# A change to a kernel

A Trainium2 kernel in Tile for eight cores. Each change is traced through the code before it is run; then its result is given, and at the end why.

## The inputs

From the reference program:

~~~python
kernel_name = 'mk_audio_tower_d1_tok_audfeat256_r4_86b171'
~~~

The reference program's inputs, by name, type and shape, before any split over the cores:

~~~text
x: bfloat16 [16, 750, 64]
L0_tok_score_proj: bfloat16 [64, 1]
L0_attn_qkv_w: bfloat16 [64, 192]
L0_attn_qkv_b: bfloat16 [192]
L0_attn_proj_w: bfloat16 [64, 64]
L0_attn_proj_b: bfloat16 [64]
L0_attn_rpb_table: bfloat16 [127, 8]
L0_ffn_Wq_pk: bfloat16 [64, 512]
L0_ffn_pk_keys: bfloat16 [2, 64, 8, 32]
L0_ffn_Wq: bfloat16 [64, 512]
L0_ffn_keys_table: bfloat16 [32768, 64]
L0_ffn_values_table: bfloat16 [32768, 64]
L0_ffn_Wo: bfloat16 [512, 64]
~~~

## The kernel

This version passes the check below.

~~~python
import numpy as np
import ml_dtypes
import concourse.bass as bass
import concourse.tile as tile
from concourse import mybir
F32 = mybir.dt.float32
BF = mybir.dt.bfloat16
I32 = mybir.dt.int32
U16 = mybir.dt.uint16
ALU = mybir.AluOpType
ACT = mybir.ActivationFunctionType
AX = mybir.AxisListType
NEG = -1.0e30
T = 125
NT = 375
KT = (124, 124, 127)
KS = (0, 124, 248)
PSUM = bass.MemoryType.PSUM
def input_shard_spec():
    return {"x": (("core_a", "core_b", "hbm"), None, None)}
def _consts():
    bf = ml_dtypes.bfloat16
    i = np.arange(128)
    lw = np.where(np.arange(1375)[None] - 625 < i[:, None], 0.5, -0.5)
    iota = np.tile(np.arange(NT, dtype=np.float32) - NT, (128, 1))
    i8 = np.tile(np.eye(8).reshape(1, 64), (128, 1))
    code = np.tile(np.arange(64, dtype=np.int32), (128, 1)).view(np.float32)
    jb = np.zeros((128, 127), np.float32)
    jb[:127] = np.eye(127)[::-1]
    cm = np.where(i[None, :T] <= i[:, None], 0.0, NEG)
    sel = np.zeros((128, 2, 128), np.float32)
    for h in range(2):
        sel[h, h] = -1.0
    rk = np.zeros((8, 16, 8, 8, 16), np.float32)
    for h in range(8):
        for k in range(16):
            rk[h, k, h, :, k] = 1.0
    bd = np.where((i[None, :] % 8) == (i // 16)[:, None], 0.0, NEG)
    return [
        [("idf", np.eye(128, dtype=np.float32))],
        [("lw", lw.astype(bf))],
        [("iota", iota)],
        [("idb", np.eye(128).astype(bf)), ("jb", jb.astype(bf)), ("i8", i8.astype(bf))],
        [("code", code)],
        [("cm", cm.astype(bf)), ("bd", bd.astype(bf)), ("sel", sel.reshape(128, 256).astype(bf))],
        [("rk", rk.reshape(128, 1024).astype(bf))],
    ]
def kernel(tc, ins, outs):
    nc = tc.nc
    V, S, P, G = nc.vector, nc.scalar, nc.tensor, nc.gpsimd
    x = ins["x"]
    out = outs[0]
    S.preload_act_table_set("natural_log_exp_and_others")
    from contextlib import ExitStack
    with ExitStack() as es:
        cp = es.enter_context(tc.tile_pool(name="const", bufs=1))
        wk = es.enter_context(tc.tile_pool(name="work", bufs=2))
        ps = es.enter_context(tc.tile_pool(name="ps", bufs=2, space=PSUM))
        psa = es.enter_context(tc.tile_pool(name="psa", bufs=1, space=PSUM))
        def bank(dt=F32, tag="bk", bufs=2):
            return ps.tile([128, 512 if dt == F32 else 1024], dt, name=tag, tag=tag, bufs=bufs)
        turn = [0]
        def bank_f(dt=F32):
            turn[0] += 1
            return bank(dt, "ba", 2) if turn[0] % 2 else bank(dt)
        def bank_c(dt=F32):
            return bank(dt, "bc", 2)
        def bank_a(dt=F32):
            return bank(dt, "ba", 2)
        def bank_r(dt=F32):
            return bank(dt, "br", 1)
        K = {}
        packs = _consts()
        def load_consts(i, eng):
            arr = np.concatenate([np.ascontiguousarray(v) for _, v in packs[i]], axis=1)
            dt = F32 if arr.dtype == np.float32 else BF
            d = nc.inline_tensor(arr, name=f"c_{i}")
            t = cp.tile(list(arr.shape), dt, name=f"k_{i}")
            eng.dma_start(out=t[:], in_=d[:, :])
            o = 0
            for name, v in packs[i]:
                K[name] = t[:, o:o + v.shape[1]]
                o += v.shape[1]
        xg = cp.tile([T, 2, 6, 66], BF, name="xg")
        xb = xg[:, :, :, 0:64]
        nc.sync.dma_start(out=xb[:, 0], in_=x[0].rearrange("(c p) f -> p c f", p=T))
        spb = cp.tile([T, 64], BF, name="spb")
        nc.sync.dma_start(out=spb[:], in_=ins["L0_tok_score_proj"].rearrange("f o -> (f o)").partition_broadcast(T))
        load_consts(0, nc.sync)
        load_consts(1, nc.sync)
        rp = ins["L0_attn_rpb_table"]
        padd = nc.dram_tensor("padd", [253, 8], BF)
        nc.sync.dma_start(out=padd[0:127, :], in_=rp[:, :])
        nc.sync.dma_start(out=padd[127:253, :], in_=rp[126:127, :].partition_broadcast(126).rearrange("p o h -> p (o h)"))
        rlb = cp.tile([127, 8], BF, name="rlb")
        nc.sync.dma_start(out=rlb[:], in_=rp[126:127, :].rearrange("o h -> (o h)").partition_broadcast(127))
        load_consts(2, nc.sync)
        wqkv = cp.tile([65, 192], BF, name="wqkv")
        nc.sync.dma_start(out=wqkv[0:64, :], in_=ins["L0_attn_qkv_w"][:, :])
        nc.sync.dma_start(out=wqkv[64:65, :], in_=ins["L0_attn_qkv_b"][:].unsqueeze(0))
        load_consts(3, nc.sync)
        kk = cp.tile([72, NT], BF, name="kk")
        V.memset(kk[64:72, :], -1.0)
        braw = wk.tile([127, 127, 8], BF, name="braw", tag="v", bufs=1)
        pa = padd[:, :]
        nc.sync.dma_start(out=braw[:].rearrange("p q h -> p (q h)"), in_=bass.AP(pa.tensor, 0, [[8, 127], [1, 1016]]))
        wpk = wk.tile([64, 512], BF, name="wpk", tag="s2", bufs=1)
        nc.sync.dma_start(out=wpk[:], in_=ins["L0_ffn_Wq_pk"][:, :])
        pkk = wk.tile([64, 2, 256], BF, name="pkk", tag="cd", bufs=1)
        nc.sync.dma_start(out=pkk[:], in_=ins["L0_ffn_pk_keys"].rearrange("p k h d -> k p (h d)"))
        wp = cp.tile([65, 64], BF, name="wp")
        nc.sync.dma_start(out=wp[0:64, :], in_=ins["L0_attn_proj_w"][:, :])
        nc.sync.dma_start(out=wp[64:65, :], in_=ins["L0_attn_proj_b"][:].unsqueeze(0))
        tab = cp.tile([128, 4, 4096], F32, name="tab")
        kt = ins["L0_ffn_keys_table"].rearrange("(h p c) d -> h p c d", h=8, p=128)
        vt = ins["L0_ffn_values_table"].rearrange("(h p c) d -> h p c d", h=8, p=128)
        raws = {}
        def table_dma(j):
            for f in range(4):
                raw = wk.tile([128, 8, 4, 64], BF, name="raw", tag="raw", bufs=5)
                cs = slice(f * 8, f * 8 + 8)
                src = (kt[2 * j], vt[2 * j], vt[2 * j + 1], kt[2 * j + 1])
                for i, r in enumerate(src):
                    nc.sync.dma_start(out=raw[:, :, i, :], in_=r[:, cs])
                raws[j, f] = raw
        table_dma(0)
        load_consts(4, nc.sync)
        load_consts(5, nc.sync)
        load_consts(6, nc.sync)
        idf, idb = K["idf"], K["idb"]
        nc.sync.dma_start(out=xb[:, 1], in_=x[1].rearrange("(c p) f -> p c f", p=T))
        wqf = cp.tile([64, 512], BF, name="wqf")
        nc.sync.dma_start(out=wqf[:], in_=ins["L0_ffn_Wq"][:, :])
        wo = cp.tile([128, 4, 64], BF, name="wo")
        nc.sync.dma_start(out=wo[:], in_=ins["L0_ffn_Wo"].rearrange("(c p) o -> p c o", p=128))
        table_dma(1)
        wqm = cp.tile([65, 576], BF, name="wqm")
        btr = cp.tile([127, 8, 127], BF, name="btr")
        bt1 = cp.tile([127, 8, T], BF, name="bt1")
        wpkT = cp.tile([128, 4, 64], BF, name="wpkT")
        pkT = cp.tile([128, 4, 64], BF, name="pkT")
        wc = cp.tile([64, 1024], BF, name="wc")
        def prep1():
            G.memset(wqm[:], 0.0)
            S.mul(wqm[:].rearrange("p (h e) -> p h e", e=72)[:, :, 0:8], wqkv[:, 0:64].rearrange("p (h e) -> p h e", e=8), 8 ** -0.5)
            G.memset(bt1[:], 0.0)
            bq = braw[:].rearrange("p q h -> p h q")
            G.tensor_tensor(btr[:], bq, rlb[:].unsqueeze(2).broadcast_to([127, 8, 127]), op=ALU.subtract)
            G.tensor_copy(bt1[:, :, 0:2], btr[:, :, T:127])
        def prep2():
            for src, dst in ((lambda q: wpk[:, q * 128:(q + 1) * 128], wpkT), (lambda q: pkk[:, q // 2, (q % 2) * 128:(q % 2) * 128 + 128], pkT)):
                b = bank_c(BF)
                for q in range(4):
                    P.transpose(b[:, q * 64:(q + 1) * 64], src(q), idb[0:64, 0:64])
                S.copy(dst[:], b[:, 0:256].rearrange("p (q c) -> p q c", q=4))
            wcv = wc[:].rearrange("c (q r k) -> c q r k", q=4, r=4)
            for r in range(4):
                b = bank_c()
                for q in range(4):
                    P.matmul(b[0:64, q * 64:(q + 1) * 64], wpkT[32 * r:32 * r + 32, q, :], pkT[32 * r:32 * r + 32, q, :], start=True, stop=True)
                S.copy(wcv[:, :, r, :], b[0:64, 0:256].rearrange("c (q k) -> c q k", q=4))
        def table_build(j):
            for f in range(4):
                rf = raws[j, f][:].rearrange("p c s d -> p (c s d)").bitcast(F32).rearrange("p (c w) -> p c w", w=128)
                for q in range(2):
                    b = bank_c()
                    for u in range(4):
                        ins = P.transpose(b[:, u * 128:(u + 1) * 128], rf[:, q * 4 + u, :], idf[:, :])
                        if j > 9 and u == 0:
                            tc.keep_in_program_order(ins)
                    o = tab[:, j, :].rearrange("p (a c) -> p c a", c=32)[:, f * 8 + q * 4:f * 8 + q * 4 + 4, :]
                    S.copy(o, b[:].rearrange("p (c a) -> p c a", c=4))
                    if q % 2:
                        yield
        def layernorm(src, dst, n):
            st = wk.tile([T, 3, 6], F32, name="st", tag="st")
            mv = wk.tile([T, 3, 2], F32, name="mv", tag="mv")
            for t in range(n):
                V.bn_stats(st[:, t, :], src[:, t, :])
                V.bn_aggr(mv[:, t, :], st[:, t, :])
            rs = wk.tile([T, 3], F32, name="rs", tag="rs")
            V.tensor_scalar(rs[:, 0:n], mv[:, 0:n, 1], 1e-5, None, op0=ALU.add)
            S.activation(rs[:, 0:n], rs[:, 0:n], ACT.Ln)
            S.activation(rs[:, 0:n], rs[:, 0:n], ACT.Exp, scale=-0.5)
            for t in range(n):
                V.tensor_scalar(dst[:, t, :], src[:, t, :], mv[:, t, 0:1], rs[:, t:t + 1], op0=ALU.subtract, op1=ALU.mult)
        def transpose_tok(src, dst):
            b = bank(BF)
            for t in range(3):
                P.transpose(b[0:64, t * 128:t * 128 + T], src[:, t, :], idb[0:T, 0:T])
            S.copy(dst.rearrange("c (t p) -> c t p", t=3), b[0:64, 0:384].rearrange("c (t p) -> c t p", t=3)[:, :, 0:T])
        h1 = [cp.tile([T, 3, 64], F32, name=f"h1_{b}") for b in range(2)]
        h2 = [cp.tile([T, 3, 64], F32, name=f"h2_{b}") for b in range(2)]
        h2T = [cp.tile([64, NT], BF, name=f"h2T_{b}") for b in range(2)]
        def token_select(b):
            pr = wk.tile([T, 6, 64], F32, name="pr", tag="fr", bufs=1)
            V.tensor_tensor(pr[:], xb[:, b], spb[:].unsqueeze(1).broadcast_to([T, 6, 64]), op=ALU.mult)
            sc = wk.tile([T, 6], F32, name="sc", tag="sc")
            V.tensor_reduce(sc[:], pr[:], axis=AX.X, op=ALU.add)
            sbs = []
            for a in range(2):
                sb = bank()
                for c in range(3):
                    P.matmul(sb[0:T, c * T:(c + 1) * T], sc[:, a * 3 + c:a * 3 + c + 1].broadcast_to([T, T]), idf[0:T, 0:T], start=True, stop=True)
                sbs.append(sb)
            ns = wk.tile([T, 6], F32, name="ns", tag="ns")
            V.tensor_scalar(ns[:], sc[:], -1.0, None, op0=ALU.mult)
            yield
            e = wk.tile([T, 6], F32, name="e", tag="gate")
            V.tensor_scalar(e[:], sc[:], -80.0, None, op0=ALU.max)
            S.activation(e[:], e[:], ACT.Exp, scale=-1.0)
            V.tensor_scalar(e[:], e[:], 1.0, None, op0=ALU.add)
            V.reciprocal(e[:], e[:])
            V.tensor_copy(xg[:, b, :, 64], e[:])
            V.tensor_tensor(xg[:, b, :, 65], e[:], xg[:, b, :, 64], op=ALU.subtract)
            yield
            rka = wk.tile([T, 2, 6], F32, name="rka", tag="rka")
            rkv = wk.tile([T, 2, 6], F32, name="rkv", tag="rkv")
            for ph in range(2):
                for c in range(6):
                    a = ph
                    ja = wk.tile([T, NT], BF, name="ja", tag="ja", bufs=2)
                    S.activation(ja[:], sbs[a][0:T, 0:NT], ACT.Sign, bias=ns[:, c:c + 1], accum_out=rka[:, a, c:c + 1])
                    a = 1 - ph
                    o = a * NT - c * T + 625
                    jv = wk.tile([T, NT], BF, name="jv", tag="jv", bufs=2)
                    V.scalar_tensor_tensor(jv[:], sbs[a][0:T, 0:NT], sc[:, c:c + 1], K["lw"][0:T, o:o + NT], op0=ALU.is_equal, op1=ALU.mult, accum_out=rkv[:, a, c:c + 1])
                    if c % 3 == 2:
                        yield
            r2 = wk.tile([T, 2, 6], F32, name="r2", tag="r2")
            V.tensor_tensor(r2[:, 0], rka[:, 0], rka[:, 1], op=ALU.add)
            V.tensor_tensor(r2[:, 1], rkv[:, 0], rkv[:, 1], op=ALU.add)
            rank = wk.tile([T, 6], F32, name="rank", tag="rank")
            V.scalar_tensor_tensor(rank[:], r2[:, 0], 0.5, r2[:, 1], op0=ALU.mult, op1=ALU.add)
            hp = bank()
            pms = [wk.tile([T, 3, NT], BF, name="pm", tag="eT", bufs=3) for _ in range(2)]
            for c in range(6):
                V.tensor_scalar(pms[c // 3][:, c % 3, :], K["iota"][0:T, :], rank[:, c:c + 1], None, op0=ALU.is_equal)
            yield
            for t in range(3):
                for c in range(6):
                    P.matmul(hp[0:T, t * 66:(t + 1) * 66], pms[c // 3][:, c % 3, t * T:(t + 1) * T], xg[:, b, c, :], start=(c == 0), stop=(c == 5))
            hv = hp[0:T, 0:198].rearrange("p (t f) -> p t f", t=3)
            gs = wk.tile([T, 3], F32, name="gs", tag="gs")
            V.tensor_reduce(gs[:], hv[:, :, 64:66], axis=AX.X, op=ALU.add)
            V.tensor_tensor(h1[b][:], hv[:, :, 0:64], gs[:].unsqueeze(2).broadcast_to([T, 3, 64]), op=ALU.mult)
            yield
        qas, vas = {}, {}
        hT = cp.tile([65, NT], BF, name="hT")
        V.memset(hT[64:65, :], 1.0)
        va = cp.tile([128, 3, 8, 9], BF, name="va")
        V.memset(va[:], 1.0)
        aTs = [cp.tile([65, T], BF, name=f"aT{i}") for i in range(2)]
        for i in range(2):
            V.memset(aTs[i][64:65, :], 1.0)
        def attn1_pre(b):
            hn = wk.tile([T, 3, 64], BF, name="hn", tag="hn", bufs=1)
            layernorm(h1[b], hn, 3)
            transpose_tok(hn, hT[0:64, :])
            yield
            pb = bank()
            P.matmul(pb[0:64, 0:NT], wqkv[:, 64:128], hT[:], start=True, stop=True)
            S.copy(kk[0:64, :], pb[0:64, 0:NT])
            yield
            pb = bank()
            for m in range(3):
                P.matmul(pb[0:KT[m], m * 64:(m + 1) * 64], hT[:, KS[m]:KS[m] + KT[m]], wqkv[:, 128:192], start=True, stop=True)
            for m in range(3):
                V.tensor_copy(va[0:KT[m], m, :, 0:8], pb[0:KT[m], m * 64:(m + 1) * 64].rearrange("p (h d) -> p h d", d=8))
            yield
        def attn1(b, t, pin=False):
            bk = bank_f if (b, t) == (0, 0) else bank
            bt = (btr[:, :, 0:T], bt1[:], None)[t]
            qm = wk.tile([72, 8, T], BF, name="qm", tag="qm", bufs=1)
            for g in range(2):
                pb = bk()
                for hh in range(4):
                    h = 4 * g + hh
                    ins = P.matmul(pb[0:64, hh * T:(hh + 1) * T], wqm[:, h * 64:(h + 1) * 64], hT[:, t * T:(t + 1) * T], start=True, stop=True)
                    if pin and h == 0:
                        tc.keep_in_program_order(ins)
                S.copy(qm[0:64, 4 * g:4 * g + 4, :].rearrange("p h t -> p (h t)"), pb[0:64, 0:4 * T])
            mx = wk.tile([T, 8], BF, name="mx", tag="mx")
            for h in range(8):
                sb = bk()
                o = sb[0:T, 0:NT]
                ql = qm[0:64, h, :]
                if t == 2:
                    P.matmul(o, ql, kk[0:64, :], start=True, stop=True)
                else:
                    P.matmul(o[:, 0:248], ql, kk[0:64, 0:248], start=True, stop=True)
                    P.matmul(o[:, 248:NT], ql, kk[0:64, 248:NT], start=True, stop=False)
                    P.matmul(o[:, 248:NT], bt[:, h, :], K["jb"][0:127, :], start=False, stop=True)
                V.tensor_reduce(mx[:, h:h + 1], o, axis=AX.X, op=ALU.max)
                if h % 2:
                    yield
            mxd = wk.tile([T, 8, 8], BF, name="mxd", tag="mxd")
            V.tensor_tensor(mxd[:], mx[:].unsqueeze(2).broadcast_to([T, 8, 8]), K["i8"][0:T, :].rearrange("p (a b) -> p a b", a=8), op=ALU.mult)
            pb = bk(BF)
            for h in range(8):
                P.transpose(pb[0:8, h * 126:h * 126 + T], mxd[:, h, :], idb[0:T, 0:T])
            S.copy(qm[64:72, :, :], pb[0:8, 0:1008].rearrange("p (h t) -> p h t", h=8)[:, :, 0:T])
            eTs = []
            for g in range(2):
                eT = wk.tile([128, 3, 4, T], BF, name="eT", tag="eT", bufs=3)
                eTs.append(eT)
                for m in range(3):
                    pb = bk()
                    n = KT[m]
                    o = pb[0:n, 0:4 * T]
                    wb_ = m == 2 and t < 2
                    P.matmul(o, kk[:, KS[m]:KS[m] + n], qm[:, 4 * g:4 * g + 4, :].rearrange("p h t -> p (h t)"), start=True, stop=not wb_)
                    if wb_:
                        P.matmul(o.rearrange("p (h t) -> p h t", h=4), K["jb"][0:127, :], bt[:, 4 * g:4 * g + 4, :], start=False, stop=True)
                    S.activation(eT[0:n, m].rearrange("p h t -> p (h t)"), o, ACT.Exp)
                yield
            ao = wk.tile([T, 64], BF, name="ao", tag="ao")
            op = bk()
            for h in range(8):
                for m in range(3):
                    P.matmul(op[0:T, h * 9:h * 9 + 9], eTs[h // 4][0:KT[m], m, h % 4, :], va[0:KT[m], m, h, :], start=(m == 0), stop=(m == 2))
            ov = op[0:T, 0:72].rearrange("p (a e) -> p a e", e=9)
            rc = wk.tile([T, 8], F32, name="rc", tag="rc")
            V.reciprocal(rc[:], ov[:, :, 8])
            V.tensor_tensor(ao[:].rearrange("p (h d) -> p h d", d=8), ov[:, :, 0:8], rc[:].unsqueeze(2).broadcast_to([T, 8, 8]), op=ALU.mult)
            yield
            aT = aTs[t % 2]
            pb = bk(BF)
            P.transpose(pb[0:64, 0:T], ao[:], idb[0:T, 0:T])
            S.copy(aT[0:64, :], pb[0:64, 0:T])
            pb = bk()
            P.matmul(pb[0:T, 0:64], aT[:], wp[:], start=True, stop=True)
            V.tensor_tensor(h2[b][:, t, :], h1[b][:, t, :], pb[0:T, 0:64], op=ALU.add)
            yield
            hn2 = wk.tile([T, 1, 64], BF, name="hn2", tag="hn2")
            layernorm(h2[b][:, t:t + 1, :], hn2, 1)
            pb = bk(BF)
            P.transpose(pb[0:64, 0:T], hn2[:, 0, :], idb[0:T, 0:T])
            S.copy(h2T[b][:, t * T:(t + 1) * T], pb[0:64, 0:T])
            yield
        idx = {}
        ils = [cp.tile([128, 4, 126], U16, name=f"il{i}") for i in range(3)]
        for i in range(3):
            V.memset(ils[i][:, :, T:126], 0)
        wbd = {}
        ubs = [cp.tile([T, 8, 16], BF, name=f"ub{i}") for i in range(2)]
        fvs = {}
        def route(b, t, h0=0, nh=8):
            if h0 == 0:
                fvs[b, t] = wk.tile([T, 8, 16], F32, name="fv", tag="fv")
                idx[b, t] = ils[t]
            fv, il = fvs[b, t], idx[b, t]
            n2 = 2 * nh
            s1 = wk.tile([T, n2, 64], F32, name="s1", tag="s1", bufs=1)
            for p in range(2):
                sm = bank_r()
                o = p * 512 + h0 * 64
                P.matmul(sm[0:T, 0:nh * 64], h2T[b][:, t * T:(t + 1) * T], wc[:, o:o + nh * 64], start=True, stop=True)
                V.scalar_tensor_tensor(s1[:, p * nh:p * nh + nh].bitcast(I32), sm[0:T, 0:nh * 64].bitcast(I32).rearrange("p (r k) -> p r k", k=64), -64, K["code"][0:T, :].bitcast(I32).unsqueeze(1).broadcast_to([T, nh, 64]), op0=ALU.bitwise_and, op1=ALU.bitwise_or)
            tp = wk.tile([T, n2, 16], F32, name="tp", tag="tp", bufs=1)
            s2 = wk.tile([T, 4, 64], F32, name="s2", tag="s2", bufs=1)
            for r in range(n2):
                V.max(tp[:, r, 0:8], s1[:, r, :])
                V.match_replace(s2[:, r % 4, :], tp[:, r, 0:8], s1[:, r, :], -3.0e38)
                V.max(tp[:, r, 8:16], s2[:, r % 4, :])
                if r % 4 == 3:
                    yield
            ia = wk.tile([T, 2, nh * 16], I32, name="ia", tag="ia")
            tpi = tp[:].bitcast(I32).rearrange("p (a h) k -> p a (h k)", a=2)
            V.tensor_scalar(ia[:, 0], tpi[:, 0], 63, None, op0=ALU.bitwise_and)
            V.tensor_scalar(ia[:, 1], tpi[:, 1], 63, 6, op0=ALU.bitwise_and, op1=ALU.logical_shift_left)
            mm = wk.tile([T, n2], F32, name="mm", tag="mm")
            V.tensor_scalar(mm[:, 0:nh], tp[:, 0:nh, 0], 1.0, None, op0=ALU.add)
            V.tensor_copy(mm[:, nh:n2], tp[:, nh:n2, 0])
            d = wk.tile([T, n2, 16], F32, name="d", tag="d", bufs=1)
            V.tensor_tensor(d[:], tp[:], mm[:].unsqueeze(2).broadcast_to([T, n2, 16]), op=ALU.subtract)
            cd = wk.tile([T, nh, 64], F32, name="cd", tag="cd", bufs=1)
            ci = wk.tile([T, nh, 64], I32, name="ci", tag="ci", bufs=1)
            iv = ia[:].rearrange("p a (h k) -> p a h k", k=16)
            o = 0
            for a0, a1, nb in ((0, 2, 16), (2, 4, 5), (4, 8, 3), (8, 16, 1)):
                na = a1 - a0
                sh = [T, nh, na, nb]
                for dst, A, B, op in ((cd, d[:, 0:nh], d[:, nh:n2], ALU.add), (ci, iv[:, 0], iv[:, 1], ALU.bitwise_or)):
                    V.tensor_tensor(dst[:, :, o:o + na * nb].rearrange("p h (a b) -> p h a b", a=na), A[:, :, a0:a1].unsqueeze(3).broadcast_to(sh), B[:, :, 0:nb].unsqueeze(2).broadcast_to(sh), op=op)
                o += na * nb
            v = wk.tile([T, nh, 62], F32, name="v", tag="v", bufs=1)
            V.scalar_tensor_tensor(v[:].bitcast(I32), cd[:, :, 0:62].bitcast(I32), -4096, ci[:, :, 0:62], op0=ALU.bitwise_and, op1=ALU.bitwise_or)
            yield
            v2 = wk.tile([T, 2, 62], F32, name="v2", tag="v2", bufs=1)
            for h in range(nh):
                f = fv[:, h0 + h, :]
                V.max(f[:, 0:8], v[:, h, :])
                V.match_replace(v2[:, h % 2, :], f[:, 0:8], v[:, h, :], -3.0e38)
                V.max(f[:, 8:16], v2[:, h % 2, :])
                if h % 4 == 3:
                    yield
            nj, j0 = nh // 2, h0 // 2
            fi = wk.tile([T, nh, 16], I32, name="fi", tag="fi")
            V.tensor_scalar(fi[:], fv[:, h0:h0 + nh].bitcast(I32), 4095, None, op0=ALU.bitwise_and)
            fr = wk.tile([T, nj, 128], F32, name="fr", tag="fr", bufs=1)
            V.tensor_copy(fr[:, 0:nj].bitcast(I32).rearrange("p j (s r k) -> p (j s) r k", s=2, r=4), fi[:, 0:2 * nj].unsqueeze(2).broadcast_to([T, 2 * nj, 4, 16]))
            pb = bank_r()
            for j in range(nj):
                P.transpose(pb[:, j * T:(j + 1) * T], fr[:, j], idf[0:T, 0:T])
            V.tensor_copy(il[:, j0:j0 + nj, 0:T], pb[:, 0:nj * T].bitcast(I32).rearrange("p (j t) -> p j t", j=nj))
            yield
        def weights(b, t):
            fv = fvs[b, t]
            u = wk.tile([T, 8, 16], F32, name="u", tag="u", bufs=1)
            V.tensor_scalar(u[:], fv[:], 1.0, None, op0=ALU.add)
            eu = wk.tile([T, 8, 16], F32, name="eu", tag="eu", bufs=1)
            S.activation(eu[:], u[:], ACT.Exp)
            z = wk.tile([T, 8], F32, name="z", tag="z")
            V.tensor_reduce(z[:], eu[:], axis=AX.X, op=ALU.add)
            S.activation(z[:], z[:], ACT.Ln)
            ub = ubs[t % 2]
            V.tensor_tensor(ub[:], u[:], z[:].unsqueeze(2).broadcast_to([T, 8, 16]), op=ALU.subtract)
            pb = bank_r(BF)
            P.transpose(pb[:, 0:T], ub[:].rearrange("p h k -> p (h k)"), idb[0:T, 0:T])
            uT = wk.tile([128, T], BF, name="uT", tag="uT")
            S.copy(uT[:], pb[:, 0:T])
            wb = wk.tile([128, 8, T], BF, name="wb", tag="wb", bufs=3)
            for h0, n in ((0, 4), (4, 4)):
                pb = bank_r()
                for hh in range(n):
                    h = h0 + hh
                    P.matmul(pb[:, hh * T:(hh + 1) * T], K["rk"][:, h * 128:(h + 1) * 128], uT[:], start=True, stop=False)
                    P.matmul(pb[:, hh * T:(hh + 1) * T], idb[:, :], K["bd"][:, 0:T], start=False, stop=True)
                S.activation(wb[:, h0:h0 + n, :].rearrange("p h t -> p (h t)"), pb[:, 0:n * T], ACT.Exp)
            wbd[b, t] = wb
            yield
        KTt = [[cp.tile([128, NT], BF, name=f"KT{b}_{j}") for j in range(4)] for b in range(2)]
        VTt = [[cp.tile([128, 3, 2, 65], BF, name=f"VT{b}_{j}") for j in range(4)] for b in range(2)]
        for b in range(2):
            for j in range(4):
                V.memset(VTt[b][j][:, :, :, 64:65], 1.0)
        gs_ = {}
        def gather(b, t, j):
            g = wk.tile([128, 2016], F32, name="g", tag="g", bufs=3)
            for c in range(2):
                G.indirect_copy(g[:, c * 1008:(c + 1) * 1008].unsqueeze(2), tab[:, j, :].unsqueeze(2), idx[b, t][:, j, c * 63:(c + 1) * 63], i_know_this_is_slow=True)
            gs_[b, t, j] = g
        def consume(b, t, j):
            g = gs_[b, t, j]
            wb = wbd[b, t]
            nb = 16
            last = 80
            kv = psa.tile([128, 2, 256], F32, name="kv", tag="acc")
            for q in range(nb // 4):
                pb = bank_c()
                gt = wk.tile([128, 4, 128], F32, name="gt", tag="gt")
                for w in range(4):
                    i = q * 4 + w
                    n = 128 if i < nb - 1 else last
                    P.transpose(pb[0:n, w * 128:(w + 1) * 128], g[:, i * 128:i * 128 + n], idf[:, :])
                if q < nb // 4 - 1:
                    S.copy(gt[:], pb[:].rearrange("p (w d) -> p w d", w=4))
                else:
                    S.copy(gt[:, 0:3], pb[:, 0:384].rearrange("p (w d) -> p w d", w=3))
                    S.copy(gt[0:last, 3], pb[0:last, 384:512])
                yield
                for w in range(4):
                    i = q * 4 + w
                    n = 128 if i < nb - 1 else last
                    for s in range(2):
                        h, slot, c0, c1 = 2 * j + s, s, i * 8, min(i * 8 + 8, T)
                        P.matmul(kv[:, slot, c0:c1], gt[0:n, w, s * 64:(s + 1) * 64].bitcast(BF), wb[0:n, h, c0:c1], start=True, stop=True)
            ts = slice(t * T, (t + 1) * T)
            V.tensor_copy(KTt[b][j][0:64, ts], kv[0:64, 0, 0:T])
            vx = wk.tile([128, T], BF, name="vx", tag="vx")
            S.copy(vx[64:128, :], kv[64:128, 0, 0:T])
            V.tensor_copy(KTt[b][j][64:128, ts], kv[64:128, 1, 0:T])
            S.copy(vx[0:64, :], kv[0:64, 1, 0:T])
            yield
            lo = 0
            pb = bank_c(BF)
            P.transpose(pb[0:T, lo:128], vx[lo:128, :], idb[lo:128, lo:128])
            S.copy(VTt[b][j][0:T, t, 0, 0:64], pb[0:T, 64:128])
            S.copy(VTt[b][j][0:T, t, 1, 0:64], pb[0:T, 0:64])
            yield
        qfs = [cp.tile([128, 2, T], BF, name=f"qf{j}") for j in range(4)]
        mTs = [cp.tile([128, T], BF, name=f"mT{i}") for i in range(2)]
        for i in range(2):
            V.memset(mTs[i][:], 0.0)
        for j in range(4):
            V.memset(qfs[j][0:64, 1, :], 0.0)
            V.memset(qfs[j][64:128, 0, :], 0.0)
        ob = cp.tile([128, 6, 64], BF, name="ob")
        V.memset(ob[:], 0.0)
        ons = {}
        def attn2(b, t, j):
            if (b, t) not in ons:
                ons[b, t] = wk.tile([T, 512], BF, name="on", tag="on")
            on = ons[b, t]
            kT, vT, qf = KTt[b][j], VTt[b][j], qfs[j]
            mT = mTs[j % 2]
            ts = slice(t * T, (t + 1) * T)
            pb = bank_a()
            P.matmul(pb[:, 0:T], wqf[:, j * 128:(j + 1) * 128], h2T[b][:, ts], start=True, stop=True)
            S.mul(qf[0:64, 0, :], pb[0:64, 0:T], 0.125)
            S.mul(qf[64:128, 1, :], pb[64:128, 0:T], 0.125)
            mx = wk.tile([T, 2], BF, name="mx2", tag="mx2")
            for s in range(2):
                sb = bank_a()
                if t:
                    P.matmul(sb[0:T, 0:t * T], qf[:, s, :], kT[:, 0:t * T], start=True, stop=True)
                P.matmul(sb[0:T, ts], qf[:, s, :], kT[:, ts], start=True, stop=False)
                P.matmul(sb[0:T, ts], idb[0:T, 0:T], K["cm"][0:T, :], start=False, stop=True)
                V.tensor_reduce(mx[:, s:s + 1], sb[0:T, 0:(t + 1) * T], axis=AX.X, op=ALU.max)
            yield
            pb = bank_a(BF)
            P.transpose(pb[0:2, 0:T], mx[:], idb[0:T, 0:T])
            S.copy(mT[0:2, :], pb[0:2, 0:T])
            eT = wk.tile([T, 2, 3, T], BF, name="eT2", tag="eT2")
            for s in range(2):
                pb = bank_a()
                for m in range(t + 1):
                    o = pb[0:T, m * T:(m + 1) * T]
                    P.matmul(o, kT[:, m * T:(m + 1) * T], qf[:, s, :], start=True, stop=False)
                    P.matmul(o, K["sel"][:, s * 128:s * 128 + T], mT[:], start=False, stop=(m < t))
                    if m == t:
                        P.matmul(o, K["cm"][0:T, :], idb[0:T, 0:T], start=False, stop=True)
                S.activation(eT[:, s, 0:t + 1].rearrange("p m n -> p (m n)"), pb[0:T, 0:(t + 1) * T], ACT.Exp)
            yield
            op = bank_a()
            for s in range(2):
                for m in range(t + 1):
                    P.matmul(op[0:T, s * 65:(s + 1) * 65], eT[:, s, m, :], vT[0:T, m, s, :], start=(m == 0), stop=(m == t))
            rc = wk.tile([T, 2], F32, name="rc2", tag="rc2")
            ov = op[0:T, 0:130].rearrange("p (s e) -> p s e", e=65)
            V.reciprocal(rc[:], ov[:, :, 64])
            V.tensor_tensor(on[:, j * 128:(j + 1) * 128].rearrange("p (s e) -> p s e", s=2), ov[:, :, 0:64], rc[:].unsqueeze(2).broadcast_to([T, 2, 64]), op=ALU.mult)
            yield
        def finish(b, t):
            on = ons[b, t]
            pb = bank_a(BF)
            for c in range(4):
                P.transpose(pb[:, c * 128:c * 128 + T], on[:, c * 128:(c + 1) * 128], idb[0:T, 0:T])
            oT = wk.tile([128, 4, T], BF, name="oT", tag="oT", bufs=1)
            S.copy(oT[:], pb[:, 0:512].rearrange("p (c n) -> p c n", c=4)[:, :, 0:T])
            pb = bank_a()
            for c in range(4):
                P.matmul(pb[0:T, 0:64], oT[:, c, :], wo[:, c, :], start=(c == 0), stop=(c == 3))
            V.tensor_tensor(ob[0:T, b * 3 + t, :], h2[b][:, t, :], pb[0:T, 0:64], op=ALU.add)
            yield
        def run(*gens):
            for g in gens:
                for _ in g:
                    pass
        def chain(*gens):
            for g in gens:
                yield from g
        run(token_select(0))
        prep1()
        run(attn1_pre(0), table_build(0), attn1(0, 0))
        prep2()
        run(route(0, 0, 0, 2))
        gather(0, 0, 0)
        table_dma(2)
        table_dma(3)
        def do(fn, *a):
            fn(*a)
            return
            yield
        first_seq = chain(route(0, 0, 2, 2), table_build(1), do(gather, 0, 0, 1), route(0, 0, 4, 4), do(lambda: None), table_build(2), do(gather, 0, 0, 2),
                          weights(0, 0), table_build(3), do(gather, 0, 0, 3))
        a01 = attn1(0, 1, True)
        next(a01)
        while True:
            if next(first_seq, 1) is not None:
                break
            next(a01, None)
        run(a01)
        def rt(b, t):
            return [wait_for(b, t), route(b, t), weights(b, t)]
        ready = set()
        cur = []
        def mark(b, t):
            ready.add((b, t))
            return
            yield
        def wait_for(b, t):
            while (b, t) not in ready:
                next(cur[0].g)
                cur[0].done += 1
            return
            yield
        NR, NA = 9, 8
        ready.add((0, 1))
        fillA = {
            (0, 0): ([attn1(0, 2), mark(0, 2), token_select(1)], NA + 8),
            (0, 1): ([attn1_pre(1), attn1(1, 0), mark(1, 0)], 3 + NA),
            (0, 2): ([attn1(1, 1), mark(1, 1)], NA),
            (1, 0): ([attn1(1, 2), mark(1, 2)], NA),
        }
        fillR = {
            (0, 0): (rt(0, 1), NR),
            (0, 1): (rt(0, 2), NR),
            (0, 2): (rt(1, 0), NR),
            (1, 0): (rt(1, 1), NR),
            (1, 1): (rt(1, 2), NR),
        }
        class Part:
            def __init__(self, gens, n, lo=0.0, hi=1.0):
                self.g, self.n, self.done, self.lo, self.hi = chain(*gens), n, 0, lo, hi
            def upto(self, frac):
                want = self.n * (frac - self.lo) / (self.hi - self.lo)
                while self.done < min(want, self.n):
                    next(self.g, None)
                    self.done += 1
            def rest(self):
                run(self.g)
        prev = None
        for b in range(2):
            for t in range(3):
                first = (b, t) == (0, 0)
                A = Part(*fillA.get((b, t), ([], 0)), 0.0, 0.9)
                cur[:] = [A]
                R = Part(*fillR.get((b, t), ([], 0)), 0.0, 0.6)
                for j in range(4):
                    if not first:
                        gather(b, t, j)
                    if prev:
                        main = chain(consume(*prev), attn2(*prev), *([finish(*prev[:2])] if prev[2] == 3 else []))
                    else:
                        main = iter(range(9))
                    for i, _ in enumerate(main):
                        frac = (j * 9 + min(i + 1, 9)) / 36.0
                        A.upto(frac)
                        R.upto(frac)
                    prev = (b, t, j)
                A.rest(); R.rest()
        run(consume(*prev), attn2(*prev), finish(*prev[:2]))
        every = wk.tile([128, 8, 384], BF, name="every", tag="g", bufs=3)
        with tc.collective(replica_groups=[list(range(8))], shared_outs=[every[:]], sems=1) as cc:
            (recv,) = cc.sems
            cc.remote_dma_broadcast_einops(every[:], ob[:].rearrange("p t f -> p (t f)"), remote_sem=recv, repeat="R p f -> S p R f")
            cc.wait_inc(recv, 16, acquire=[every[:]])
        ev = every[0:T].rearrange("p r (t f) -> p (r t) f", f=64)
        od = out.rearrange("b n f -> (b n) f").rearrange("(a p) f -> p a f", p=T)
        nc.sync.dma_start(out=od, in_=ev)
~~~

## The check

Each version is built for the chip and then run in the instruction-level simulator with its race detector on. The run must end, and the outputs must be finite and agree with the reference within bounds. A version can fail by a data race, a semaphore race, a deadlock, NaN or inf, wrong values, a read of memory that it has not written, or a refusal by the build. The simulator fills memory that was never written with NaN and refuses most reads of bytes that still belong to an earlier tile. Tile gives a tile its slot at its first write; tiles of one tag take their slots in the order in which the code first writes them, while other ready work may be reordered; a deadlock over slots is found when the kernel is built. The race detector takes semaphore waits and drains, with what follows from them, as order. Queue order serves between TensorE's matmuls and transposes, except in the row-tile case below; on another engine it does not order a compute instruction's write after an earlier compute instruction's read, whatever the distance. It also counts as data races, when nothing orders them, two engines on one PSUM bank and 32-partition quadrant, reads included; two matmuls from different row tiles of one tiling mode into one bank and quadrant; and two Pool instructions in which different Q7 cores both read or both write the same 16 partitions, the cores being counted from each operand's start partition. A wait on an engine's compute instruction covers its earlier compute instructions. Most reads of SBUF or PSUM bytes last written under another tensor's name are refused, padding included.

## Change 1, to the kernel above

~~~diff
--- before.py
+++ after.py
@@ -36,6 +36,10 @@
         for k in range(16):
             rk[h, k, h, :, k] = 1.0
     bd = np.where((i[None, :] % 8) == (i // 16)[:, None], 0.0, NEG)
+    su = np.zeros((128, 32, 2, 64), np.float32)
+    for r in range(64):
+        su[r, :, :, r] = 1.0
+        su[64 + r, r // 2, r % 2, :] = 1.0
     return [
         [("idf", np.eye(128, dtype=np.float32))],
         [("lw", lw.astype(bf))],
@@ -44,6 +48,7 @@
         [("code", code)],
         [("cm", cm.astype(bf)), ("bd", bd.astype(bf)), ("sel", sel.reshape(128, 256).astype(bf))],
         [("rk", rk.reshape(128, 1024).astype(bf))],
+        [("su", su.reshape(128, 4096).astype(bf))],
     ]
 def kernel(tc, ins, outs):
     nc = tc.nc
@@ -407,21 +412,22 @@
             yield
         def weights(b, t):
             fv = fvs[b, t]
+            n = 8 if b == 0 else 6
             u = wk.tile([T, 8, 16], F32, name="u", tag="u", bufs=1)
-            V.tensor_scalar(u[:], fv[:], 1.0, None, op0=ALU.add)
+            V.tensor_scalar(u[:, 0:n], fv[:, 0:n], 1.0, None, op0=ALU.add)
             eu = wk.tile([T, 8, 16], F32, name="eu", tag="eu", bufs=1)
-            S.activation(eu[:], u[:], ACT.Exp)
+            S.activation(eu[:, 0:n], u[:, 0:n], ACT.Exp)
             z = wk.tile([T, 8], F32, name="z", tag="z")
-            V.tensor_reduce(z[:], eu[:], axis=AX.X, op=ALU.add)
-            S.activation(z[:], z[:], ACT.Ln)
+            V.tensor_reduce(z[:, 0:n], eu[:, 0:n], axis=AX.X, op=ALU.add)
+            S.activation(z[:, 0:n], z[:, 0:n], ACT.Ln)
             ub = ubs[t % 2]
-            V.tensor_tensor(ub[:], u[:], z[:].unsqueeze(2).broadcast_to([T, 8, 16]), op=ALU.subtract)
+            V.tensor_tensor(ub[:, 0:n], u[:, 0:n], z[:, 0:n].unsqueeze(2).broadcast_to([T, n, 16]), op=ALU.subtract)
             pb = bank_r(BF)
             P.transpose(pb[:, 0:T], ub[:].rearrange("p h k -> p (h k)"), idb[0:T, 0:T])
             uT = wk.tile([128, T], BF, name="uT", tag="uT")
             S.copy(uT[:], pb[:, 0:T])
             wb = wk.tile([128, 8, T], BF, name="wb", tag="wb", bufs=3)
-            for h0, n in ((0, 4), (4, 4)):
+            for h0, n in ((0, 4), (4, n - 4)):
                 pb = bank_r()
                 for hh in range(n):
                     h = h0 + hh
@@ -429,6 +435,76 @@
                     P.matmul(pb[:, hh * T:(hh + 1) * T], idb[:, :], K["bd"][:, 0:T], start=False, stop=True)
                 S.activation(wb[:, h0:h0 + n, :].rearrange("p h t -> p (h t)"), pb[:, 0:n * T], ACT.Exp)
             wbd[b, t] = wb
+            yield
+        dn = {}
+        def dense_setup():
+            su = [wk.tile([128, 2048], BF, name=f"su{i}", tag="raw", bufs=5) for i in range(2)]
+            d = nc.inline_tensor(np.ascontiguousarray(packs[-1][0][1]), name="c_su")
+            for i in range(2):
+                nc.sync.dma_start(out=su[i][:], in_=d[:, i * 2048:(i + 1) * 2048])
+            dn["su"] = su
+            dn["we"] = wk.tile([128, 4, 512], BF, name="we", tag="raw", bufs=5)
+            dn["hl"] = wk.tile([128, 3, 4, T], BF, name="HL", tag="raw", bufs=5)
+            dn["rz"] = wk.tile([128, 3, 2, T], F32, name="rz", tag="raw", bufs=5)
+        def table_dense():
+            dn["tab"] = tab[:, 3, :].bitcast(BF).rearrange("p (h c d) -> p h c d", h=2, c=32)
+            for h in range(2):
+                for src, o in ((ins["L0_ffn_keys_table"], 64 * h), (ins["L0_ffn_values_table"], 64 - 64 * h)):
+                    nc.sync.dma_start(out=dn["tab"][:, h, :, o:o + 64], in_=src[(6 + h) * 4096:(7 + h) * 4096, :].rearrange("(c p) d -> p c d", p=128))
+        def route_d(b, t):
+            sm = bank_r()
+            for p in range(2):
+                P.matmul(sm[0:T, p * 128:(p + 1) * 128], h2T[b][:, t * T:(t + 1) * T], wc[:, p * 512 + 384:(p + 1) * 512], start=True, stop=True)
+            sd = wk.tile([T, 4, 64], F32, name="sd", tag="s1", bufs=1)
+            S.copy(sd[:], sm[0:T, 0:256].rearrange("p (r k) -> p r k", k=64))
+            tp = wk.tile([T, 4, 16], F32, name="tpd", tag="tp", bufs=1)
+            s2 = wk.tile([T, 4, 64], F32, name="s2d", tag="s2", bufs=1)
+            for r in range(4):
+                V.max(tp[:, r, 0:8], sd[:, r, :])
+                V.match_replace(s2[:, r, :], tp[:, r, 0:8], sd[:, r, :], -3.0e38)
+                V.max(tp[:, r, 8:16], s2[:, r, :])
+            yield
+            d = wk.tile([T, 4, 16], F32, name="dd", tag="d", bufs=1)
+            V.tensor_tensor(d[:], tp[:], tp[:, :, 0:1].broadcast_to([T, 4, 16]), op=ALU.subtract)
+            cd = wk.tile([T, 2, 62], F32, name="cdd", tag="cd", bufs=1)
+            o = 0
+            for a0, a1, nb in ((0, 2, 16), (2, 4, 5), (4, 8, 3), (8, 16, 1)):
+                na = a1 - a0
+                sh = [T, 2, na, nb]
+                V.tensor_tensor(cd[:, :, o:o + na * nb].rearrange("p h (a b) -> p h a b", a=na), d[:, 0:2, a0:a1].unsqueeze(3).broadcast_to(sh), d[:, 2:4, 0:nb].unsqueeze(2).broadcast_to(sh), op=ALU.add)
+                o += na * nb
+            fd = wk.tile([T, 2, 16], F32, name="fd", tag="fi")
+            v2 = wk.tile([T, 2, 62], F32, name="v2d", tag="v2", bufs=1)
+            for h in range(2):
+                V.max(fd[:, h, 0:8], cd[:, h, :])
+                V.match_replace(v2[:, h, :], fd[:, h, 0:8], cd[:, h, :], -3.0e38)
+                V.max(fd[:, h, 8:16], v2[:, h, :])
+            th = wk.tile([T, 2], F32, name="th", tag="th", bufs=1)
+            V.tensor_scalar(th[:], fd[:, :, 15], -80.0, 1.0 + 2.0 ** -15, op0=ALU.max, op1=ALU.mult)
+            V.tensor_scalar(th[:], th[:], 1.0e-20, None, op0=ALU.subtract)
+            yield
+            hf = wk.tile([T, 2, 128], F32, name="hf", tag="v", bufs=1)
+            for h in range(2):
+                V.tensor_scalar(hf[:, h, 0:64], sd[:, h, :], tp[:, h, 0:1], th[:, h:h + 1], op0=ALU.subtract, op1=ALU.subtract)
+                V.tensor_scalar(hf[:, h, 64:128], sd[:, 2 + h, :], tp[:, 2 + h, 0:1], None, op0=ALU.subtract)
+            hl = wk.tile([T, 2, 2, 128], BF, name="hl", tag="ci", bufs=1)
+            V.tensor_copy(hl[:, 0], hf[:])
+            V.tensor_tensor(hl[:, 1], hf[:], hl[:, 0], op=ALU.subtract)
+            pb = bank_r(BF)
+            for q in range(4):
+                P.transpose(pb[:, q * 128:q * 128 + T], hl[:, q // 2, q % 2, :], idb[0:T, 0:T])
+            S.copy(dn["hl"][:, t], pb[:, 0:512].rearrange("p (q n) -> p q n", q=4)[:, :, 0:T])
+            yield
+            e = wk.tile([T, 2, 16], F32, name="ed", tag="eu", bufs=1)
+            V.tensor_tensor(e[:], fd[:], th[:].unsqueeze(2).broadcast_to([T, 2, 16]), op=ALU.subtract)
+            S.activation(e[:], e[:], ACT.Exp)
+            z = wk.tile([T, 2], F32, name="zd", tag="z")
+            V.tensor_reduce(z[:], e[:], axis=AX.X, op=ALU.add)
+            V.reciprocal(z[:], z[:])
+            pb = bank_r()
+            for s in range(2):
+                P.matmul(pb[:, s * T:(s + 1) * T], z[:, s:s + 1].broadcast_to([T, 128]), idf[0:T, 0:T], start=True, stop=True)
+            S.copy(dn["rz"][:, t], pb[:, 0:2 * T].rearrange("p (s n) -> p s n", s=2))
             yield
         KTt = [[cp.tile([128, NT], BF, name=f"KT{b}_{j}") for j in range(4)] for b in range(2)]
         VTt = [[cp.tile([128, 3, 2, 65], BF, name=f"VT{b}_{j}") for j in range(4)] for b in range(2)]
@@ -479,6 +555,39 @@
             S.copy(VTt[b][j][0:T, t, 0, 0:64], pb[0:T, 64:128])
             S.copy(VTt[b][j][0:T, t, 1, 0:64], pb[0:T, 0:64])
             yield
+        def put_v(b, t, j, vx):
+            pb = bank_c(BF)
+            P.transpose(pb[0:T, 0:128], vx[:], idb[:, :])
+            S.copy(VTt[b][j][0:T, t, 0, 0:64], pb[0:T, 64:128])
+            S.copy(VTt[b][j][0:T, t, 1, 0:64], pb[0:T, 0:64])
+        def dense(b, t):
+            HL, rz, su, we, td = dn["hl"][:, t], dn["rz"][:, t], dn["su"], dn["we"], dn["tab"]
+            kv = bank_r()
+            for h in range(2):
+                for g in range(8):
+                    pb = bank()
+                    for cc in range(4):
+                        c = 4 * g + cc
+                        o = pb[:, cc * T:(cc + 1) * T]
+                        sc = su[c // 16][:, (c % 16) * 128:(c % 16 + 1) * 128]
+                        P.matmul(o, sc, HL[:, h, :], start=True, stop=False)
+                        P.matmul(o, sc, HL[:, 2 + h, :], start=False, stop=True)
+                    w, e = we[:, g % 2, 0:4 * T], we[:, 2 + g % 2, 0:4 * T]
+                    S.activation(e, pb[:, 0:4 * T], ACT.Exp)
+                    V.scalar_tensor_tensor(w, pb[:, 0:4 * T], 0.0, e, op0=ALU.is_ge, op1=ALU.mult)
+                    yield
+                    for cc in range(4):
+                        c = 4 * g + cc
+                        P.matmul(kv[:, h * 256:h * 256 + T], td[:, h, c, :], w[:, cc * T:(cc + 1) * T], start=(c == 0), stop=(c == 31))
+            ts = slice(t * T, (t + 1) * T)
+            V.tensor_tensor(KTt[b][3][0:64, ts], kv[0:64, 0:T], rz[0:64, 0], op=ALU.mult)
+            V.tensor_tensor(KTt[b][3][64:128, ts], kv[64:128, 256:256 + T], rz[64:128, 1], op=ALU.mult)
+            vx = wk.tile([128, T], BF, name="vxd", tag="vx")
+            V.tensor_tensor(vx[0:64, :], kv[0:64, 256:256 + T], rz[0:64, 1], op=ALU.mult)
+            V.tensor_tensor(vx[64:128, :], kv[64:128, 0:T], rz[64:128, 0], op=ALU.mult)
+            yield
+            put_v(b, t, 3, vx)
+            yield
         qfs = [cp.tile([128, 2, T], BF, name=f"qf{j}") for j in range(4)]
         mTs = [cp.tile([128, T], BF, name=f"mT{i}") for i in range(2)]
         for i in range(2):
@@ -491,7 +600,7 @@
         ons = {}
         def attn2(b, t, j):
             if (b, t) not in ons:
-                ons[b, t] = wk.tile([T, 512], BF, name="on", tag="on")
+                ons[b, t] = wk.tile([T, 512], BF, name="on", tag="on", bufs=2)
             on = ons[b, t]
             kT, vT, qf = KTt[b][j], VTt[b][j], qfs[j]
             mT = mTs[j % 2]
@@ -573,7 +682,9 @@
             next(a01, None)
         run(a01)
         def rt(b, t):
-            return [wait_for(b, t), route(b, t), weights(b, t)]
+            if b == 0:
+                return [wait_for(b, t), route(b, t), weights(b, t)]
+            return [wait_for(b, t), route(b, t, 0, 6), weights(b, t), route_d(b, t)]
         ready = set()
         cur = []
         def mark(b, t):
@@ -582,24 +693,27 @@
             yield
         def wait_for(b, t):
             while (b, t) not in ready:
-                next(cur[0].g)
+                next(cur[0].g, None)
                 cur[0].done += 1
             return
             yield
         NR, NA = 9, 8
         ready.add((0, 1))
+        dense_setup()
         fillA = {
             (0, 0): ([attn1(0, 2), mark(0, 2), token_select(1)], NA + 8),
             (0, 1): ([attn1_pre(1), attn1(1, 0), mark(1, 0)], 3 + NA),
             (0, 2): ([attn1(1, 1), mark(1, 1)], NA),
             (1, 0): ([attn1(1, 2), mark(1, 2)], NA),
         }
+        ND = NR - 2 + 4
         fillR = {
             (0, 0): (rt(0, 1), NR),
             (0, 1): (rt(0, 2), NR),
-            (0, 2): (rt(1, 0), NR),
-            (1, 0): (rt(1, 1), NR),
-            (1, 1): (rt(1, 2), NR),
+            (0, 2): (rt(1, 0), ND),
+            (1, 0): ([*rt(1, 1), *rt(1, 2)], 2 * ND),
+            (1, 1): ([dense(1, 0), attn2(1, 0, 3), finish(1, 0), dense(1, 1)], 18 + 4 + 18),
+            (1, 2): ([dense(1, 2), attn2(1, 1, 3), finish(1, 1), attn2(1, 2, 3)], 18 + 4 + 3),
         }
         class Part:
             def __init__(self, gens, n, lo=0.0, hi=1.0):
@@ -617,16 +731,20 @@
                 first = (b, t) == (0, 0)
                 A = Part(*fillA.get((b, t), ([], 0)), 0.0, 0.9)
                 cur[:] = [A]
-                R = Part(*fillR.get((b, t), ([], 0)), 0.0, 0.6)
-                for j in range(4):
+                R = Part(*fillR.get((b, t), ([], 0)), 0.0, 0.6 if b == 0 else 0.95)
+                nj = 4 if b == 0 else 3
+                for j in range(nj):
                     if not first:
                         gather(b, t, j)
+                    if (b, t, j) == (0, 2, 3):
+                        table_dense()
+                    last = prev and prev[2] == (3 if prev[0] == 0 else 2)
                     if prev:
-                        main = chain(consume(*prev), attn2(*prev), *([finish(*prev[:2])] if prev[2] == 3 else []))
+                        main = chain(consume(*prev), attn2(*prev), *([finish(*prev[:2])] if last and prev[0] == 0 else []))
                     else:
                         main = iter(range(9))
                     for i, _ in enumerate(main):
-                        frac = (j * 9 + min(i + 1, 9)) / 36.0
+                        frac = (j * 9 + min(i + 1, 9)) / (9.0 * nj)
                         A.upto(frac)
                         R.upto(frac)
                     prev = (b, t, j)
~~~

### Trace

1. Hunks in order.
- `_consts`: adds `su`, [128, 4096] bf16, as `packs[7]`.
- `weights`: head count `n` is 8 or 6; touches `u`, `eu`, `z`, `ub`, `wb`.
- `dense_setup`: five tiles under tag `raw` (bufs=5).
- `table_dense`: DMAs into `tab[:, 3, :]`.
- `route_d`: tags `s1, tp, s2, d, cd, fi, v2, th, v, ci, eu, z`, PSUM `br`.
- `put_v`, `dense`: PSUM `br`, `bk`, `bc`; tag `vx`.
- `on`: bufs=2, already the pool default.
- `rt`, `wait_for`, `fillA/R`, main loop: batch 1 gathers three of four j; j=3 goes through `dense`.

2. `su`. `su[r,:,:,r]=1` and `su[64+r, r//2, r%2, :]=1`. For chunk c, column (s,k) holds ones in rows k and 64+2c+s. So `P.matmul(o, sc, HL[:, h, :])` gives HL[k]+HL[64+2c+s]. Chunk 0 covers second indices 0 and 1, chunk 16 covers 32 and 33, chunk 31 covers 62 and 63. The index is (2c+s)·64+k = 128c+p, matching `"(c p) d -> p c d"`. `route` forms low bits from half 0 and `logical_shift_left` 6 from half 1, the same index. Slice `su[c // 16]` spans 16·128 = 2048 columns. Consistent.

3. `weights` with n=6. Is anything unwritten read? `P.transpose(... ub[:] ...)` reads heads 6 and 7, not written for b=1. `ubs` are const-pool tiles: `ubs[0]` was filled at (0,0) and (0,2), `ubs[1]` at (0,1), all eight heads, same name, finite. `rk` has zeros against those rows. The tuple `((0, 4), (4, n - 4))` is evaluated once, before `n` is rebound, so it gives 4 and 2. `consume` for b=1 has h = 2j+s ≤ 5, within the written `wb` heads. Closed by `nj = 4 if b == 0 else 3`.

4. `route(b,t,0,6)`. n2=12; `s1` rows 0..11 are written by two passes of 384 columns. `fr` has nj=3, `il[:, 0:3]` is written, and j=3 is never gathered for b=1. Yields: 3, then 1, then 1 (h=3), then 1, total 6; `weights` 1; `route_d` 4. ND = 9−2+4 = 11 agrees.

5. Tag `raw`. The 16 table tiles are first written by `table_dma` before `dense_setup()`, and `first_seq` has run out (its default 1 ends the loop). Then come su0, su1, HL, rz, we in first-write order: five tiles in five slots, with no later `raw` tile. Bytes: 4096, 4096, 3000, 3000, 4096 against a 4096 slot. The table tiles' readers precede in code, so the slots drain. No cycle. Space grows only by tag `th`.

6. `table_dense`. Could it overwrite table 3 under a gather? It is called at (0,2,3) after `gather(b, t, j)`, the last indirect read of `tab[:, 3, :]`. The destination is a bitcast view of the same tile, so its DMA is ordered after those reads by Tile's tracking. Shape: 4096 fp32 = 8192 bf16 = 2·32·128. Four DMAs cover columns o=0/64 of both heads, so all is written before `dense(1,0)`. Descriptors: 4096 runs over 16 engines, far below the limit.

7. `route_d` values. Columns `p*512+384..+512` are heads 6 and 7 of half p, since `wc` is (q r k) with 512 per half. `sd` rows are p0h6, p0h7, p1h6, p1h7; `d[:, 0:2]` and `d[:, 2:4]` pair them. `cd` fill: 32+10+12+8 = 62, complete. `th` is the 16th sum lowered by 2^-15 relative; two bf16 parts leave about 2^-17 relative on each term. For a kept element both terms are at most |th| in size, so the sixteen stay included. A seventeenth enters only if nearly tied. Exponents reach about 80, e^80 ≈ 5.5e34, finite in bf16, and 16 of them stay below the fp32 maximum. `rz` is the reciprocal of their sum, about 1e-36 at smallest, still normal.

8. `route_d` legality. `tensor_scalar` with `tp` and `th` pointers: both fp32, so they share a dtype, as the Trainium skill's VectorE page requires. Four transposes at column q·128, 125 wide: an odd count zeroes the half-word after it, column 125, which is unread (`[:, :, 0:T]`). HL receives 128 partitions by 4 by T, all of what `dense` reads. The fp32 broadcast matmul gives z[n] on all 128 partitions.

9. `dense` PSUM. In `pb` each chunk's two-matmul group closes before the next `start=True`. In `kv`, h=0 accumulates columns 0:125, then h=1 starts at 256 with `start=(c == 0)`. By the Trainium skill's PSUM page that clears bits, not data, in the bank. Could h=1's first matmul overtake h=0's last? It needs `w` of h=1, g=0 in `we[:, 0]`, hence h=0, g=6 finished. The g=7 operands precede it in code through the same ScalarE, VectorE and TensorE steps. A swap would need later work chosen over earlier work; nothing printed calls for one, and by the Tile page two TensorE instructions on one bank of one tile keep queue order. `pb` is read by ScalarE, then by VectorE, which also needs `e`, so no simultaneous bank reads.

10. `dense` values. h=0: keys on rows 0–63, values on 64–127; h=1 the reverse at column 256. KT takes `kv[0:64, 0:T]` and `kv[64:128, 256:]`; `vx` takes the other halves; `put_v` maps 64:128 to s=0 as `consume` does. Each VectorE product has one PSUM input.

11. Slots while interleaved. `br` (one buffer) is held by `kv` for a whole `dense`; during (1,1) and (1,2) no route or weights runs, and `attn2`, `finish` use `ba`, `consume` uses `bc` and `acc`. `bk` users other than `dense` end with `A.rest()` of (1,0). `vx`: one from `consume`, one from `dense`, two buffers.

12. `attn2` for j=3 interleaves with j=1, both on `mTs[1]`. Can j=3 overwrite it between write and read? `S.copy(mT[0:2, :]...)` and its matmuls lie in one segment between yields, so Tile's order keeps them paired. `eT2` and `mx2` hold at most one per chain, two buffers each. `qfs[3]` is used only by j=3.

13. Order of late work. In (1,0), R holds 22 steps; `wb(1,2)` reuses `wb(0,2)`'s slot. By the end of j=0 R has made about 8 of 22 steps, so `weights(1,2)` comes after `consume(0,2,3)`. `finish(1,0)` is step 22 of 40 in (1,1), while j=0 reaches about 14, so `attn2(1,0,2)` precedes it. `finish(1,1)` is step 22 of 25 in (1,2), while j=0 reaches about 9. `ons(1,2)` takes the slot of `ons(1,0)`, released by R in (1,1). `finish(1,2)` comes after `R.rest()`, with all four j done. `wait_for(1,2)` pulls from A, which holds `mark(1,2)`, so it ends.

14. Weighing. No race, slot cycle, unwritten read or index error was found. The riskiest new access is the DMA over `tab[:, 3, :]`, closed by `table_dense()` following `gather(0,2,3)` on the same tile. Next is `kv`'s two groups in one bank, closed by the queue order that Tile keeps between two TensorE instructions on one bank of one tile. Near-ties in the threshold leave some numeric doubt. The forecast is a pass.

Verdict before the run: it passes the check (chance of passing: 80 in 100).

### Result

The version passed the check.

## Why change 1 passed

A near version was refused by the build:

~~~text
ValueError: Not enough space for pool "work" with 98.4375 kb per partition, max_allocated=0 in MemoryType.SB. There was 97.5625 kb per partition left
Pool allocated at kernel.py:69
~~~

From that version to this one:

~~~diff
--- before.py
+++ after.py
@@ -480,5 +480,5 @@
                 V.match_replace(v2[:, h, :], fd[:, h, 0:8], cd[:, h, :], -3.0e38)
                 V.max(fd[:, h, 8:16], v2[:, h, :])
-            th = wk.tile([T, 2], F32, name="th", tag="th")
+            th = wk.tile([T, 2], F32, name="th", tag="th", bufs=1)
             V.tensor_scalar(th[:], fd[:, :, 15], -80.0, 1.0 + 2.0 ** -15, op0=ALU.max, op1=ALU.mult)
             V.tensor_scalar(th[:], th[:], 1.0e-20, None, op0=ALU.subtract)
@@ -499,5 +499,5 @@
             V.tensor_tensor(e[:], fd[:], th[:].unsqueeze(2).broadcast_to([T, 2, 16]), op=ALU.subtract)
             S.activation(e[:], e[:], ACT.Exp)
-            z = wk.tile([T, 2], F32, name="zd", tag="zd")
+            z = wk.tile([T, 2], F32, name="zd", tag="z")
             V.tensor_reduce(z[:], e[:], axis=AX.X, op=ALU.add)
             V.reciprocal(z[:], z[:])
@@ -601,5 +601,5 @@
         def attn2(b, t, j):
             if (b, t) not in ons:
-                ons[b, t] = wk.tile([T, 512], BF, name="on", tag="on", bufs=3)
+                ons[b, t] = wk.tile([T, 512], BF, name="on", tag="on", bufs=2)
             on = ons[b, t]
             kT, vT, qf = KTt[b][j], VTt[b][j], qfs[j]
@@ -713,6 +713,6 @@
             (0, 2): (rt(1, 0), ND),
             (1, 0): ([*rt(1, 1), *rt(1, 2)], 2 * ND),
-            (1, 1): ([dense(1, 0), attn2(1, 0, 3), dense(1, 1)], 18 + 3 + 18),
-            (1, 2): ([attn2(1, 1, 3), dense(1, 2), attn2(1, 2, 3)], 3 + 18 + 3),
+            (1, 1): ([dense(1, 0), attn2(1, 0, 3), finish(1, 0), dense(1, 1)], 18 + 4 + 18),
+            (1, 2): ([dense(1, 2), attn2(1, 1, 3), finish(1, 1), attn2(1, 2, 3)], 18 + 4 + 3),
         }
         class Part:
@@ -750,5 +750,4 @@
                     prev = (b, t, j)
                 A.rest(); R.rest()
-        run(finish(1, 0), finish(1, 1))
         run(consume(*prev), attn2(*prev), finish(*prev[:2]))
         every = wk.tile([128, 8, 384], BF, name="every", tag="g", bufs=3)
~~~

The easiest place to break was SBUF space in pool `work`, followed by the order that the saving depends on. The near version asked for 98.4375 kb where 97.5625 kb was left. It was over by 0.875 kb, which is 896 bytes per partition.

Three lines differ in size. `tag="on", bufs=3` held one more [T, 512] bf16 slot, 512·2 = 1024 bytes. `th` with the default two buffers and a separate tag `zd` added only 8- and 8-byte tiles plus padding. Dropping the third `on` slot therefore covers the 896 bytes by itself.

Two slots suffice only because of order. The near version ran `run(finish(1, 0), finish(1, 1))` after the loop, so `ons[1, 0]`, `ons[1, 1]` and `ons[1, 2]` were all live at once. The passing version puts `finish(1, 0)` in the list of (1, 1), and that list is drained by `R.rest()` before `attn2(1, 2, 0)` first writes the third tile. `finish(1, 0)` is step 22, while 15 steps have run by the end of j=0, so it also follows `attn2(1, 0, 2)`. Two slots with the old order are not run; by the code the third first write would wait on a reader issued later.

The capacity rule comes from the message, and the slot rule from the check.

On a chip. No chip run of this version is shown, and a pass in the simulator leaves that open.

The trace in hindsight. The forecast was right. Step 13 decided it: `ons(1,2)` takes the slot that `finish(1, 0)` frees, and its step counts recount correctly (18+3+1 = 22 for both finishes). 

Step 5's "Space grows only by tag `th`" holds: every other new tile reuses a tag at no more than its old size, `raw` at 4096 bytes included. No total was formed, so the narrow margin went unseen.

Step 9's "nothing printed calls for one" was the weaker ground; the queue order that Tile keeps between two TensorE instructions on one bank of one tile is what fixes it. The pass settles for this build that the two groups in `kv` gave right values. It also settles step 14's near-tie doubt for the tested inputs.

To carry over. When a change defers a reader such as `finish`, count how many tiles of its tag are live at the next first write. Either `bufs` covers that count and the pool has room for it, or the reader must be able to run before that write.
